# A change to a kernel

A Trainium2 kernel in raw Bass. Each change is traced through the code before it is run; then its result is given, and at the end why.

## The inputs

The reference program's inputs, by name, type and shape:

~~~text
L0_attn_x: float32 [2, 1024, 128]
L0_attn_miu_x: float32 [1, 1, 128]
L0_attn_lambda_: float32 [5, 1, 1, 128]
L0_attn_A_lora: float32 [128, 160]
L0_attn_B_lora: float32 [5, 32, 128]
L0_attn_td_miu: float32 [1, 1, 128]
L0_attn_td_A: float32 [128, 64]
L0_attn_td_B: float32 [64, 128]
L0_attn_u: float32 [2, 64]
L0_attn_Wr: float32 [128, 128]
L0_attn_Wk: float32 [128, 128]
L0_attn_Wv: float32 [128, 128]
L0_attn_Wg: float32 [128, 128]
L0_attn_Wo: float32 [128, 128]
L0_attn_gn_gamma: float32 [128]
L0_attn_gn_beta: float32 [128]
L0_ffn_router_w: float32 [128, 16]
L0_ffn_w1: float32 [16, 128, 256]
L0_ffn_b1: float32 [16, 256]
L0_ffn_w2: float32 [16, 256, 128]
L0_ffn_b2: float32 [16, 128]
L0_c: float32 [2, 128]
L0_wmod: float32 [128, 768]
L1_attn_Wq: float32 [128, 512]
L1_attn_Wk: float32 [128, 512]
L1_attn_Wv: float32 [128, 512]
L1_attn_Wo: float32 [512, 128]
L1_ffn_gate_w: float32 [8, 128]
L1_ffn_w1: float32 [8, 128, 704]
L1_ffn_w2: float32 [8, 704, 128]
L1_ffn_w3: float32 [8, 128, 704]
L1_c: float32 [2, 128]
L1_wmod: float32 [128, 768]
~~~

## The kernel

This version passes the check below. Parts that the changes do not touch are left out, as marked.

~~~python
from contextlib import ExitStack
import numpy as np
import concourse.bass as bass
from concourse import mybir
F32 = mybir.dt.float32
I32 = mybir.dt.int32
U32 = mybir.dt.uint32
ALU = mybir.AluOpType
ACT = mybir.ActivationFunctionType
AX = mybir.AxisListType
P = 128
BATCH, SEQ, C = 2, 1024, 128
# ... lines 13 to 15 left out
RW_HEADS, RW_DIM = 2, 64
LORA = 32
MIXES = 5
TD_RANK = 64
LEAF = 32
GN_EPS = 1e-5 * RW_HEADS
# ... lines 22 to 39 left out
def shape_constants():
# ... lines 41 to 46 left out
    parts["head2"] = (row // RW_DIM == col // RW_DIM)
# ... lines 48 to 51 left out
    s, t = row % LEAF, np.arange(LEAF)[None, :]
# ... lines 53 to 63 left out
    at, cols = {}, 0
    for name, a in parts.items():
        at[name] = (cols, cols + a.shape[1])
        cols += a.shape[1]
    return at, np.concatenate([np.asarray(a, np.float32) for a in parts.values()], axis=1)
CONST_AT, _ = shape_constants()
CONST_COLS = max(b for _, b in CONST_AT.values())
def bass_adaln_stack(nc, t, out):
    ctx = ExitStack()
    with ctx:
        def sb(name, shape, dt=F32):
            return ctx.enter_context(nc.sbuf_tensor(name, shape, dt))
        def sem(name):
            return ctx.enter_context(nc.semaphore(name))
# ... lines 78 to 87 left out
        quad = ctx.enter_context(nc.psum_tensor("quad", [P, 4, 512], F32))
        bank = [quad[:, i, :] for i in range(4)]
        bank.append(None)
        pair = ctx.enter_context(nc.psum_tensor("pair", [P, 1024], F32))
        bank[4] = ctx.enter_context(nc.psum_tensor("bank6", [P, 512], F32))
# ... lines 93 to 100 left out
        t["moe1_acc"] = nc.dram_tensor("moe1_acc", (BATCH * SEQ + P, C), F32, kind="Internal").ap()
# ... lines 102 to 110 left out
        with nc.cleanup_on_exit():
            rwkv_phase(nc, t, const, x_bc, eps_pow, mod_col, mod_row, bank, pair, cst, W0T, s_w0, mv0, rstd0, W1, s_w1, W2,
                       s_w2, sbw[:, 0], h_all, blank, s_fill)
        halves = [pair[:, 0:512], pair[:, 512:1024]]
        with nc.sbuf_tensor("hT_all", [P, TILES, P], F32) as hT_all:
            with nc.cleanup_on_exit():
                expert_phase(nc, t, x_sb, h_all, eps_pow, mod_row, mod_col, bank + halves, cst, hT_all)
            with nc.cleanup_on_exit():
                layer1_phase(nc, t, x_sb, x_bc, eps_pow, sbw[:, 1], mod_row, quad, bank, pair, cst, hT_all, W1, s_w1,
                             W2, s_w2, s_fill, blank, out)
def rwkv_parameters(t):
    return {
        "lamb": ([P, MIXES], t["lambda_cols"]),
# ... lines 124 to 128 left out
        "a_lora": ([P, MIXES * LORA], t["L0_attn_A_lora"]),
        "b_pad": ([P, MIXES, C], t["b_lora_rows"].rearrange("f k n -> k f n")),
# ... lines 131 to 134 left out
def setup_phase(nc, t, const, x_sb, eps_pow, mod_col, mod_row, sbw, bank, cst, W0T, s_w0, mv, rstd,
                blank):
    with ExitStack() as ctx:
        def sb(name, shape, dt=F32):
            return ctx.enter_context(nc.sbuf_tensor(name, shape, dt))
# ... lines 140 to 189 left out
        def _(dve):
# ... lines 191 to 207 left out
            for layer in range(2):
                dve.wait_ge(s_rows, layer + 1)
                rows = bank[1 + layer][:, :].rearrange("p (g b n) -> p g b n", g=2, b=BATCH)
# ... lines 211 to 213 left out
                dve.tensor_scalar(sgn[:, layer], rows, 0.0, 2.0, ALU.is_ge, ALU.mult).then_inc(s_clamp, 1)
# ... lines 215 to 220 left out
                                     in1=absr[:, :, :, :, :].rearrange("p l g b n -> p (l g b n)"),
                                     op0=ALU.add, op1=ALU.mult).then_inc(s_clamp, 1)
            for layer in range(2):
                srows = bank[3 + layer][:, :].rearrange("p (k b n) -> p k b n", k=2, b=BATCH)
                dve.tensor_scalar(sbw[:, layer, 0], srows[:, 0], 0.0, None, ALU.add).then_inc(s_clamp, 1)
                dve.tensor_scalar(sbw[:, layer, 1], srows[:, 1], 1.0, None, ALU.add).then_inc(s_clamp, 1)
            dve.wait_ge(s_clamp, 11)
            dve.wait_ge(s_colv, 4)
        @block.tensor
        def _(pe):
            pe.wait_ge(s_silu, 3)
            pe.wait_ge(s_wmod, 16)
            for layer in range(2):
                for n, part in enumerate((0, 1, 3, 4)):
                    at = (layer * 4 + n) * 2
                    last = pe.matmul(bank[0][:, at:at + 2], wmod[:, layer, part * C:(part + 1) * C],
                                     silu_c[:, layer, :], start=True, stop=True)
            last.then_inc(s_cols, 1)
            for layer in range(2):
                for g, part in enumerate((2, 5)):
                    for b in range(BATCH):
                        at = (g * 2 + b) * C
                        pe.matmul(bank[1 + layer][:, at:at + C], silu_c[:, layer, b:b + 1].to_broadcast([P, P]),
                                  wmod[:, layer, part * C:(part + 1) * C], start=True, stop=True)
                for k, part in enumerate((3, 4)):
                    for b in range(BATCH):
                        at = (k * 2 + b) * C
                        last = pe.matmul(bank[3 + layer][:, at:at + C], silu_c[:, layer, b:b + 1].to_broadcast([P, P]),
                                         wmod[:, layer, part * C:(part + 1) * C], start=True, stop=True)
                last.then_inc(s_rows, 1)
def rwkv_phase(nc, t, const, x_bc, eps_pow, mod_col, mod_row, bank, pair, cst, W0T, s_w0, mv, rstd, W1, s_w1, W2, s_w2, sbw,
               h_all, blank, s_fill):
    with ExitStack() as ctx:
        def sb(name, shape, dt=F32):
            return ctx.enter_context(nc.sbuf_tensor(name, shape, dt))
        def sem(name):
            return nc.alloc_semaphore(name)
        N = BATCH * P
        lamb, miu, td_miu, bonus, gamma, beta = (W0T[n] for n in ("lamb", "miu", "td_miu", "bonus", "gamma", "beta"))
        a_lora, b_pad, td_a, td_b, wT = (W0T[n] for n in ("a_lora", "b_pad", "td_a", "td_b", "wT"))
        xn = sb("xn", [P, BATCH, C])
        hT = sb("hT", [P, BATCH, P + 1])
# ... lines 263 to 269 stand in the diff
        rl1 = [sb(f"rl{m}", [P, N]) for m in range(1, LEVELS + 1)]
        kl1 = [sb(f"kl{m}", [P, N]) for m in range(1, LEVELS + 1)]
        tot1 = [sb(f"tot{m}", [P, N >> m]) for m in range(1, LEVELS + 1)]
        rls = [[sb(f"rl0_{q}", [P, N])] + rl1 for q in range(2)]
        kls = [[sb(f"kl0_{q}", [P, N])] + kl1 for q in range(2)]
        tots = [[sb(f"tot0_{q}", [P, N])] + tot1 for q in range(2)]
        rd = sb("rd", [P, N])
        kd = sb("kd", [P, N])
        vs = [sb(f"v_sb{q}", [P, BATCH, C]) for q in range(2)]
        eg = sb("eg", [P, N])
        gT = sb("gT", [P, N])
        prod = sb("prod", [P, 4, 160])
        leafs = sb("leafs", [P, 4, LEAF])
        att = sb("att", [P, 4, P])
        ktm = sb("ktm", [P, BATCH, P])
        state = sb("state", [P, BATCH, P])
        kv = sb("kv", [P, BATCH, P])
        gst = sb("gst", [P, 4, 6])
        gmv = sb("gmv", [P, 4, 2])
        grs = sb("grs", [P, 4])
        yn = sb("yn", [P, BATCH, C])
        zT = sb("zT", [P, BATCH, P])
        gated = sb("gated", [P, BATCH, C])
        s_zero = sem("s_zero")
        s_xn = sem("s_xn")
        s_xt = sem("s_xt")
        s_ht = sem("s_ht")
        s_dxa = sem("s_dxa")
        s_xm = sem("s_xm")
        s_lora = sem("s_lora")
        s_lh = sem("s_lh")
        s_mix = sem("s_mix")
        s_scaled = sem("s_scaled")
        s_xx = sem("s_xx")
        s_proj = sem("s_proj")
        s_td = sem("s_td")
        s_tw = sem("s_tw")
        s_ew = sem("s_ew")
        s_evac = sem("s_evac")
        s_diag = sem("s_diag")
        s_r = sem("s_r")
        s_k = sem("s_k")
        s_tot = sem("s_tot")
        s_rc = sem("s_rc")
        s_leafmm = sem("s_leafmm")
        s_prod = sem("s_prod")
        s_leaf = sem("s_leaf")
        s_att = sem("s_att")
        s_off = sem("s_off")
        s_ktT = sem("s_ktT")
        s_ktm = sem("s_ktm")
        s_kv = sem("s_kv")
        s_state = sem("s_state")
        s_gn = sem("s_gn")
        s_grs = sem("s_grs")
        s_yn = sem("s_yn")
        s_zt = sem("s_zt")
        s_z = sem("s_z")
        s_zg = sem("s_zg")
        s_o = sem("s_o")
        s_gate = sem("s_gate")
        s_gated = sem("s_gated")
        s_gT = sem("s_gT")
        s_iter = sem("s_iter")
        h_bc = h_all[:, :, :].rearrange("p (b c) n -> p b c n", b=BATCH)
        nst = sb("nst", [P, BATCH, 6])
        nmv = sb("nmv", [P, BATCH, 2])
        nrstd = sb("nrstd", [P, BATCH])
        s_nst, s_nrstd, s_nmod = sem("s_nst"), sem("s_nrstd"), sem("s_nmod")
        block = ctx.enter_context(nc.Block())
        flat = "p b n -> p (b n)"
        lv = [mm for mm in range(LEVELS)]
        def halves(a, m):
# ... lines 343 to 348 stand in the diff
                sp.dma_start(W1[n][:, :], t["L1_attn_W" + n]).then_inc(s_w1, 16)
            sp.dma_start(W1["o"][:, :, :], t["L1_attn_Wo"].rearrange("(j p) n -> p j n", p=P)).then_inc(s_w1, 16)
            w2e = W2[:, :].rearrange("p (e n) -> p e n", e=E1_LIVE)
            for u in range(3):
                a, w = u * 2 * P, min(2 * P, F1 - u * 2 * P)
                for k, n in enumerate(("w1", "w3")):
                    sp.dma_start(w2e[:, :, 2 * a + k * w:2 * a + (k + 1) * w],
                                 t["moe_" + n][:, :, a:a + w].rearrange("e k n -> k e n")).then_inc(s_w2, 16)
            for e in range(E1_LIVE):
                sp.dma_start(w2e[:, e, 2 * F1:2 * F1 + FULL1 * C].rearrange("p (f n) -> p f n", f=FULL1), t["moe_w2"][e, 0:FULL1 * P, :].rearrange("(f p) n -> p f n", p=P))\
                    .then_inc(s_w2, 16)
            sp.dma_start(w2e[0:TAIL1, :, 2 * F1 + FULL1 * C:], t["moe_w2"][:, FULL1 * P:F1, :].rearrange("e p n -> p e n"))\
                .then_inc(s_w2, 16)
            sp.dma_start(t["moe1_slots"].rearrange("(q p) n -> p q n", p=P),
                         blank[:, None, :].to_broadcast([P, SLOTS1 // P, PAY])).then_inc(s_fill, 16)
        LOADS = 16 * len(W0T)
        def start(eng, i):
            if not isinstance(i, int) or i:
                eng.wait_ge(s_state, i * 3)
            eng.wait_ge(s_gT, i + 1)
        def steps(eng, front, step, tail):
            front()
            step(0, 0, True, False)
            for j in range(0, CHUNKS // 2 - 1):
                step(j * 2 + 1, 1, True, True)
                step(j * 2 + 2, 0, True, True)
            step(CHUNKS - 1, 1, False, True)
            for part in tail:
                part(CHUNKS - 1, 1)
        @block.vector
        def _(dve):
            dve.wait_ge(s_w0, LOADS)
            dve.memset(state[:, :, :], 0.0).then_inc(s_zero, 1)
            dve.memset(att[:, :, :], 0.0).then_inc(s_zero, 1)
            dve.memset(hT[:, :, P:P + 1], 0.0).then_inc(s_zero, 1)
            dve.wait_ge(s_zero, 3)
            def norm(n):
                dve.tensor_copy(hT[:, :, 0:1], hT[:, :, P:P + 1]).then_inc(s_xn, 1)
                for b in range(BATCH):
                    dve.tensor_scalar(xn[:, b, :], x_bc[:, b, bass.ds(n, 1), :],
                                      mv[:, bass.ds(n + b * CHUNKS, 1), 0:1], rstd[:, bass.ds(n + b * CHUNKS, 1)],
                                      ALU.subtract, ALU.mult).then_inc(s_xn, 1)
            def lora_input(n):
                dve.wait_ge(s_dxa, n + 1)
                dve.scalar_tensor_tensor(out=xm[:, :, :], in0=dxa[:, :, :], scalar=miu[:, 0:1], in1=hT[:, :, 1:],
# ... lines 394 to 404 stand in the diff
                                         op1=ALU.mult).then_inc(s_gate, 1)
            def front():
                norm(0)
                lora_input(0)
                mix(0)
            y = bank[5][:, 0:N].rearrange("p (u n) -> p u n", u=4)
            def statistics(n, q):
                for u in range(4):
                    dve.bn_stats(gst[:, u, :], y[:, u, :]).then_inc(s_gn, 1)
                dve.wait_ge(s_gn, n * 8 + 4)
                dve.nop(nofuse=True)
                for u in range(4):
                    dve.bn_aggr(gmv[:, u, :], gst[:, u, :]).then_inc(s_gn, 1)
            def normalise(n, q):
                dve.wait_ge(s_grs, n * 2 + 2)
                for u in range(4):
                    dve.tensor_scalar(yn[:, u // 2, (u % 2) * RW_DIM:(u % 2 + 1) * RW_DIM], y[:, u, :], gmv[:, u, 0:1],
                                      grs[:, u:u + 1], ALU.subtract, ALU.mult).then_inc(s_yn, 1)
            def output(n, q):
                dve.wait_ge(s_o, n + 1)
                dve.wait_ge(s_iter, n + 1)
                dve.scalar_tensor_tensor(out=gated[:, :, :], in0=bank[4][:, 0:N].rearrange("p (b n) -> p b n", b=BATCH),
                                         scalar=0.5, in1=mod_row[:, 0, 0], op0=ALU.mult, op1=ALU.mult)\
                    .then_inc(s_gated, 1)
            def moe_input(n, q):
                dve.wait_ge(s_iter, n + 2)
                for b in range(BATCH):
                    dve.bn_stats(nst[:, b, :], x_bc[:, b, bass.ds(n, 1), :]).then_inc(s_nst, 1)
                dve.wait_ge(s_nst, n * 4 + 2)
                dve.nop(nofuse=True)
                for b in range(BATCH):
                    dve.bn_aggr(nmv[:, b, :], nst[:, b, :]).then_inc(s_nst, 1)
                dve.wait_ge(s_nst, n * 4 + 4)
                for b in range(BATCH):
                    dve.scalar_tensor_tensor(out=h_bc[:, b, bass.ds(n, 1), :], in0=x_bc[:, b, bass.ds(n, 1), :],
                                             scalar=nmv[:, b, 0:1], in1=sbw[:, 1, b:b + 1, :], op0=ALU.subtract,
                                             op1=ALU.mult).then_inc(s_nmod, 1)
                dve.wait_ge(s_nrstd, n * 2 + 2)
                dve.wait_ge(s_nmod, n * 4 + 2)
                for b in range(BATCH):
                    hn = h_bc[:, b, bass.ds(n, 1), :]
                    dve.scalar_tensor_tensor(out=hn, in0=hn, scalar=nrstd[:, b:b + 1], in1=sbw[:, 0, b:b + 1, :],
                                             op0=ALU.mult, op1=ALU.add).then_inc(s_nmod, 1)
            def step(i, q, prepare, tail):
                rl, kl, tot = rls[q], kls[q], tots[q]
# ... lines 450 to 454 left out
                rh, kh = halves(rl[0], 0), halves(kl[0], 0)
# ... lines 456 to 459 left out
                for m in lv:
# ... lines 461 to 466 left out
                    dve.tensor_tensor(halves(rl[m + 1], m)[:, :, 1], halves(rl[m], m)[:, :, 1],
# ... lines 468 to 479 left out
                scores = pair[:, :].rearrange("p (u n) -> p u n", u=4)
# ... lines 481 to 484 left out
                dve.tensor_reduce(leafs[:, :, :], prod[:, :, :].rearrange("p u (l n) -> p u n l", n=LEAF), AX.X,
                                  ALU.add).then_inc(s_leaf, 1)
                dve.wait_ge(s_leaf, i + 1)
                for k in range(4):
                    rows = slice(k * LEAF, (k + 1) * LEAF)
                    dve.tensor_copy(att[rows, :, rows], leafs[rows, :, :]).then_inc(s_att, 1)
# ... lines 491 to 501 left out
        def _(pool):
            pool.sem_inc(s_iter, 1)
            def difference(n):
                pool.wait_ge(s_ht, n * 2 + 2)
                pool.wait_ge(s_xn, n * 3 + 1)
                pool.tensor_tensor(dxa[:, :, :], hT[:, :, 0:P], hT[:, :, 1:], ALU.subtract).then_inc(s_dxa, 1)
            def mix(n):
                for f in range(MIXES):
                    pool.wait_ge(s_scaled, n * MIXES + (f + 1))
                    pool.tensor_tensor(xx[:, f], xx[:, f], hT[:, :, 1:], ALU.add).then_inc(s_xx, 1)
# ... lines 512 to 527 left out
                pool.tensor_tensor(x_bc[:, :, bass.ds(n, 1), :], x_bc[:, :, bass.ds(n, 1), :],
                                   gated[:, :, None, :], ALU.add).then_inc(s_iter, 1)
            def moe_deviation(n, q):
                pool.wait_ge(s_nst, n * 4 + 4)
                pool.nop(nofuse=True)
                pool.tensor_scalar(nrstd[:, :], nmv[:, :, 1], LN_EPS, None, ALU.add).then_inc(s_nrstd, 1)
                pool.wait_ge(s_nrstd, n * 2 + 1)
                pool.tensor_tensor(nrstd[:, :], nrstd[:, :], eps_pow[:, 0:BATCH], ALU.pow).then_inc(s_nrstd, 1)
            def step(i, q, prepare, tail):
                kl, tot = kls[q], tots[q]
                start(pool, i)
                for m in lv:
                    if m:
                        pool.wait_ge(s_tot, i * LEVELS + m)
                        pool.wait_ge(s_k, i * LEVELS + m)
                        pool.wait_ge(s_rc, i * 2 * LEVELS + 2 * m)
                    pool.tensor_tensor(halves(kl[m + 1], m)[:, :, 0], halves(kl[m], m)[:, :, 0],
                                       per(tot[m], m)[:, :, 1:2].to_broadcast([P, N >> (m + 1), 1 << m]),
                                       ALU.mult).then_inc(s_k, 1)
                    if prepare and m == 1:
                        difference(i + 1)
                    if tail and m == 0:
                        deviation(i - 1, 1 - q)
                    if tail and m == 2:
                        gated_heads(i - 1, 1 - q)
                if tail:
                    add(i - 1, 1 - q)
                if prepare:
                    mix(i + 1)
                if tail:
                    moe_deviation(i - 1, 1 - q)
            steps(pool, front, step, (deviation, gated_heads, add, moe_deviation))
            pool.wait_ge(s_iter, CHUNKS + 1)
        @block.scalar
        def _(act):
            act.wait_ge(s_w0, LOADS)
            def modulate(n):
                act.wait_ge(s_xt, n + 1)
                act.wait_ge(s_xn, n * 3 + 1)
                for b in range(BATCH):
                    act.activation(hT[:, b, 1:], bank[1][:, b * P:(b + 1) * P], ACT.Identity,
                                   bias=mod_col[:, 0, 0, b:b + 1], scale=mod_col[:, 0, 1, b:b + 1]).then_inc(s_ht, 1)
# ... lines 570 to 576 stand in the diff
            def take_k_v(n, q):
                act.wait_ge(s_proj, n * 3 + 1)
                act.activation(kls[q][0][:, :], bank[2][:, 0:N], ACT.Copy).then_inc(s_evac, 1)
                act.activation(vs[q][:, :, :], bank[2][:, N:2 * N].rearrange("p (b n) -> p b n", b=BATCH),
                               ACT.Copy).then_inc(s_evac, 1)
            def take_decay_r_g(n, q):
                act.wait_ge(s_td, n * 2 + 2)
                act.activation(ew[:, :], bank[1][:, N:2 * N], ACT.Exp, bias=td_miu[:, 0:1]).then_inc(s_ew, 1)
                act.wait_ge(s_ew, n * 2 + 1)
                act.activation(tots[q][0][:, :], ew[:, :], ACT.Exp, scale=-1.0).then_inc(s_ew, 1)
                act.wait_ge(s_proj, n * 3 + 2)
                act.activation(rls[q][0][:, :], bank[3][:, 0:N], ACT.Copy).then_inc(s_evac, 1)
                act.wait_ge(s_proj, n * 3 + 3)
                act.activation(eg[:, :], bank[0][:, N:2 * N], ACT.Tanh, scale=0.5).then_inc(s_gT, 1)
            def front():
                modulate(0)
                lora_tanh(0)
                decay_tanh(0)
                take_k_v(0, 0)
                take_decay_r_g(0, 0)
            def scale_heads(n, q):
                act.wait_ge(s_zt, n + 1)
                act.activation(zT[:, :, :], bank[4][:, N:2 * N].rearrange("p (b n) -> p b n", b=BATCH), ACT.Identity,
                               bias=beta[:, 0:1], scale=gamma[:, 0:1]).then_inc(s_z, 1)
            def step(i, q, prepare, tail):
                rl, kl = rls[q], kls[q]
                start(act, i)
                for m in lv:
                    if m:
                        act.wait_ge(s_r, i * LEVELS + m)
                        act.wait_ge(s_k, i * LEVELS + m)
                        act.wait_ge(s_rc, i * 2 * LEVELS + 2 * m)
                    act.activation(halves(rl[m + 1], m)[:, :, 0], halves(rl[m], m)[:, :, 0],
                                   ACT.Copy).then_inc(s_rc, 1)
                    act.activation(halves(kl[m + 1], m)[:, :, 1], halves(kl[m], m)[:, :, 1],
                                   ACT.Copy).then_inc(s_rc, 1)
                    if prepare and m == 0:
                        modulate(i + 1)
                    if tail and m == 1:
                        scale_heads(i - 1, 1 - q)
                    if prepare and m == 3:
                        lora_tanh(i + 1)
                act.wait_ge(s_ktT, i + 1)
                act.activation(ktm[:, :, :], bank[4][:, 0:N].rearrange("p (b n) -> p b n", b=BATCH),
                               ACT.Copy).then_inc(s_ktm, 1)
                if prepare:
                    decay_tanh(i + 1)
                    take_k_v(i + 1, 1 - q)
                scores = pair[:, :].rearrange("p (u n) -> p u n", u=4)
                act.wait_ge(s_leaf, i + 1)
                act.activation(att[0:64, :, 64:128], scores[0:64, :, 160:224], ACT.Copy).then_inc(s_off, 1)
                act.activation(att[0:32, :, 32:64], scores[0:32, :, 224:256], ACT.Copy).then_inc(s_off, 1)
                act.activation(att[64:96, :, 96:128], scores[64:96, :, 224:256], ACT.Copy).then_inc(s_off, 1)
                if prepare:
                    take_decay_r_g(i + 1, 1 - q)
            steps(act, front, step, (scale_heads,))
        @block.tensor
        def _(pe):
            pe.wait_ge(s_w0, LOADS)
            def transpose_x(n):
                pe.wait_ge(s_xn, n * 3 + 3)
                for b in range(BATCH):
                    last = pe.transpose(bank[1][:, b * P:(b + 1) * P], xn[:, b, :], cst("ident"))
                last.then_inc(s_xt, 1)
# ... lines 641 to 658 stand in the diff
                          stop=True).then_inc(s_td, 1)
                pe.wait_ge(s_xx, n * MIXES + 3)
                pe.matmul(bank[2][:, 0:N], wT[:, 0, :], xx[:, 1].rearrange(flat), start=True, stop=True)
                for b in range(BATCH):
                    last = pe.matmul(bank[2][:, N + b * P:N + (b + 1) * P], xx[:, 2, b, :], wT[:, 1, :], start=True,
                                     stop=True)
                last.then_inc(s_proj, 1)
                pe.wait_ge(s_tw, n + 1)
                pe.matmul(bank[1][:, N:2 * N], td_b[:, :], tw[:, :], start=True, stop=True).then_inc(s_td, 1)
                pe.wait_ge(s_xx, n * MIXES + 4)
                pe.matmul(bank[3][:, 0:N], wT[:, 2, :], xx[:, 3].rearrange(flat), start=True,
                          stop=True).then_inc(s_proj, 1)
                pe.wait_ge(s_xx, n * MIXES + 5)
                pe.matmul(bank[0][:, N:2 * N], wT[:, 3, :], xx[:, 4].rearrange(flat), start=True,
                          stop=True).then_inc(s_proj, 1)
            def front():
                transpose_x(0)
                lora(0)
                mix(0)
                project(0)
            def leaf_scores(slot, k_op, r_op):
                for u in range(4):
                    h, b = u // 2, u % 2
                    rows = slice(h * RW_DIM, (h + 1) * RW_DIM)
                    for k in range(4):
                        cols = slice(b * P + k * LEAF, b * P + (k + 1) * LEAF)
                        pe.matmul(pair[k * LEAF:(k + 1) * LEAF, u * 256 + slot * LEAF:u * 256 + (slot + 1) * LEAF],
                                  k_op[rows, cols], r_op[rows, cols], start=True, stop=True,
                                  tile_position=(h * RW_DIM, k * LEAF))
            def transpose_heads(n, q):
                pe.wait_ge(s_yn, n * 4 + 4)
                for b in range(BATCH):
                    last = pe.transpose(bank[4][:, N + b * P:N + (b + 1) * P], yn[:, b, :], cst("ident"))
                last.then_inc(s_zt, 1)
            def keep_busy(count):
                for _ in range(count):
                    pe.matmul(bank[4][:, 0:N], cst("ident"), const[:, 0:N], start=True, stop=True)
            def output(n, q):
                pe.wait_ge(s_zg, n + 1)
                for b in range(BATCH):
                    last = pe.matmul(bank[4][:, b * P:(b + 1) * P], zT[:, b, :], wT[:, 4, :], start=True, stop=True)
                last.then_inc(s_o, 1)
            def step(i, q, prepare, tail):
                rl, kl, v_sb = rls[q], kls[q], vs[q]
                if tail:
                    keep_busy(5)
                start(pe, i)
                if prepare:
                    transpose_x(i + 1)
                if tail:
                    keep_busy(2)
                pe.wait_ge(s_diag, i * 4 + 4)
                pe.nop(nofuse=True)
                leaf_scores(0, kd, rd)
                for m in (1, 2, 3, 4):
                    pe.wait_ge(s_r, i * LEVELS + m)
                    pe.wait_ge(s_k, i * LEVELS + m)
                    pe.wait_ge(s_rc, i * 2 * LEVELS + 2 * m)
                    pe.nop(nofuse=True)
                    leaf_scores(m, kl[m], rl[m])
                    if tail and m == 1:
                        keep_busy(2)
                        transpose_heads(i - 1, 1 - q)
                    if prepare and m == 2:
                        lora(i + 1)
                    if tail and m == 3:
                        output(i - 1, 1 - q)
                if prepare:
                    mix(i + 1)
                pe.wait_ge(s_r, i * LEVELS + 6)
# ... lines 729 to 745 stand in the diff
                pe.wait_ge(s_rc, i * 2 * LEVELS + 14)
                if tail:
                    pe.wait_ge(s_gated, i)
                for b in range(BATCH):
                    last = pe.transpose(bank[4][:, b * P:(b + 1) * P], kl[7][:, b * P:(b + 1) * P], cst("ident"))
                last.then_inc(s_ktT, 1)
                if prepare:
                    project(i + 1)
                pe.wait_ge(s_att, i * 4 + 4)
                pe.wait_ge(s_off, i * 3 + 3)
                for b in range(BATCH):
                    pe.matmul(bank[5][:, b * P:(b + 1) * P], rl[7][:, b * P:(b + 1) * P], state[:, b, :],
                              start=True, stop=False, skip_group_check=True)
                    for h in range(RW_HEADS):
                        pe.matmul(bank[5][:, b * P + h * RW_DIM:b * P + (h + 1) * RW_DIM], att[:, h * BATCH + b, :],
                                  v_sb[:, b, h * RW_DIM:(h + 1) * RW_DIM], start=False, stop=True,
                                  skip_group_check=True)
                pe.wait_ge(s_ktm, i + 1)
                for b in range(BATCH):
                    last = pe.matmul(bank[5][:, N + b * P:N + (b + 1) * P], ktm[:, b, :], v_sb[:, b, :], start=True,
                                     stop=True, skip_group_check=True)
                last.then_inc(s_kv, 1)
            steps(pe, front, step, (transpose_heads, output))
def expert_phase(nc, t, x_sb, h_all, eps_pow, mod_row, mod_col, bank, cst, hT_all):
    with ExitStack() as ctx:
        def sb(name, shape, dt=F32):
            return ctx.enter_context(nc.sbuf_tensor(name, shape, dt))
        def sem(name):
            return nc.alloc_semaphore(name)
        GROUP = 4
        NG = TILES // GROUP
        DEPTH = len(bank)
        HALF = DEPTH // 2
        ROUNDS = SLOT_TILES // DEPTH
        FILLS = SLOTS * C // (P * 1024)
        router = sb("router", [P, E0])
        zero = sb("zero", [P, 1024])
        st = sb("r_st", [P, TILES, 6])
        mv = sb("r_mv", [P, TILES, 2])
        rstd = sb("r_rstd", [P, TILES])
        hT = [sb(f"r_hT{g}", [P, GROUP, P]) for g in range(NG)]
# ... lines 787 to 821 left out
        s_scaled, s_added, s_nst = sem("e_s_scaled"), sem("e_s_added"), sem("e_s_nst")
# ... lines 823 to 868 left out
        def _(pool):
# ... lines 870 to 882 left out
            for g in range(NG):
                part = slice(g * GROUP, (g + 1) * GROUP)
# ... lines 885 to 911 left out
        def _(dve):
# ... lines 913 to 927 left out
            flat = "p e c -> p (e c)"
            dve.tensor_tensor_scan(incl[:, :, :].rearrange(flat), cst("restart"), oh[:, :, :].rearrange(flat), 0.0,
# ... lines 930 to 982 left out
            for g in range(NG):
# ... lines 984 to 990 left out
                part = slice(g * GROUP, (g + 1) * GROUP)
# ... lines 992 to 1063 left out
def layer1_phase(nc, t, x_sb, x_bc, eps_pow, sbw, mod_row, quad, bank, pair, cst, hT_all, W, s_w1, W2, s_w2, s_fill,
                 blank, out):
    with ExitStack() as ctx:
        def sb(name, shape, dt=F32):
            return ctx.enter_context(nc.sbuf_tensor(name, shape, dt))
# ... lines 1069 to 1073 left out
        D = HL_DIM
# ... lines 1075 to 1087 left out
        proj, token, left, right = pair[:, 0:512], pair[:, 512:1024], bank[4], bank[5]
# ... lines 1089 to 1150 left out
        up, most, rest = bank[0:3], bank[3], pair[:, 0:2 * P]
        turned = pair[:, 512:512 + P]
# ... lines 1153 to 1161 left out
        def live(i, k, d, last=UNITS):
# ... lines 1163 to 1178 left out
        def routed(i, k, at):
            if k % PER != at:
                return None
            m = i + k // PER - (1 if at >= 3 else 2)
            return m if not isinstance(m, int) or m >= 0 else None
        def head(h):
            return slice(h * D, (h + 1) * D)
        WIDTH = (2 * P, 2 * P, F1 - 4 * P)
        @block.tensor
        def _(pe):
# ... lines 1189 to 1202 left out
            def project(i, k):
# ... lines 1204 to 1206 left out
                cols = slice(j * P, (j + 1) * P)
# ... lines 1208 to 1238 left out
            def products(i, k):
# ... lines 1240 to 1242 left out
                if live(i, k, 1):
                    q = unit(i, k, 1)[1]
                    for a in range(2):
                        for h in H:
                            last = pe.matmul(quad[:, h, a * P:(a + 1) * P], qk[q][head(h), 1 - a, :],
                                             qk[q][head(h), a, :], start=True, stop=True, tile_position=(h * D, 0))
                if live(i, k, -1):
                    q = unit(i, k, -1)[1]
                    pe.wait_ge(s_ac, now + 1)
                    for h in H:
                        last = pe.matmul(quad[:, h, 2 * P:3 * P], qk[q][head(h), 0, :], aT[q][head(h), :], start=True,
                                         stop=True, tile_position=(h * D, 0))
                if last is not None:
                    last.then_inc(s_row, 1)
            def from_states(i, k):
# ... lines 1258 to 1263 left out
                if live(i, k, 0):
                    for h in H:
                        pe.matmul(left[head(h), 0:P], states[k][head(h), 2 * D:3 * D], qk[k][head(h), 1, :],
                                  start=True, stop=False, tile_position=(h * D, h * D), skip_group_check=True)
                if live(i, k, -2):
                    q = unit(i, k, -2)[1]
                    for part, of in ((2, aT[q][:, :]), (1, qk[q][:, 0, :])):
                        for h in H:
                            pe.matmul(left[head(h), P:2 * P], states[q][head(h), part * D:(part + 1) * D],
                                      of[head(h), :], start=(part == 2 and not live(i, k, 0)), stop=False,
                                      tile_position=(h * D, h * D), skip_group_check=True)
                if live(i, k, 0):
# ... lines 1276 to 1281 left out
                    for h in H:
                        pe.matmul(right[head(h), 0:P], states[k][head(h), 0:D], qk[k][head(h), 0, :], start=True,
                                  stop=False, tile_position=(h * D, h * D), skip_group_check=True)
# ... lines 1285 to 1292 left out
            def from_chunk(i, k):
                new, old = masked[(k - 1) % 4], masked[(k - 3) % 4]
                if live(i, k, 0):
                    for h in H:
                        last = pe.matmul(left[head(h), 0:P], vt[k][:, head(h)], new[:, h, P:2 * P], start=False,
                                         stop=True, tile_position=(0, h * D), skip_group_check=True)
                if live(i, k, -2):
                    q = unit(i, k, -2)[1]
                    for h in H:
                        pe.matmul(left[head(h), P:2 * P], vt[q][:, head(h)], new[:, h, 2 * P:3 * P], start=False,
                                  stop=False, tile_position=(0, h * D), skip_group_check=True)
                    for h in H:
                        last = pe.matmul(left[head(h), P:2 * P], kg[q][:, 1, head(h)], old[:, h, 0:P], start=False,
                                         stop=True, tile_position=(0, h * D), skip_group_check=True)
# ... lines 1307 to 1311 left out
                if live(i, k, 0):
                    for h in H:
                        last = pe.matmul(right[head(h), 0:P], kg[k][:, 0, head(h)], new[:, h, 0:P], start=False,
                                         stop=True, tile_position=(0, h * D), skip_group_check=True)
                if live(i, k, -2, LAST):
                    q = unit(i, k, -2)[1]
                    for h in H:
                        pe.matmul(right[head(h), P:P + 2 * D], kqt[q][:, 0, head(h)], kg[q][:, :, head(h)],
                                  start=False, stop=True, tile_position=(0, h * D), skip_group_check=True)
                    for h in H:
                        last = pe.matmul(right[head(h), P + 2 * D:P + 3 * D], kqt[q][:, 1, head(h)],
                                         vt[q][:, head(h)], start=False, stop=True, tile_position=(0, h * D),
# ... lines 1324 to 1490 left out
        def _(dve):
# ... lines 1492 to 1565 left out
            def step(i, k):
# ... lines 1567 to 1581 left out
                for at, part in ((3, stats), (4, centre), (5, normalise), (7, logits), (0, top2)):
                    m = routed(i, k, at)
# ... lines 1584 to 1638 left out
            def hidden(i, k, u):
                dve.wait_ge(f_sa, (i * U + k) * 3 + (u + 1))
                at, w = u * 2 * P, WIDTH[u]
                dve.tensor_tensor(hh[k][:, at:at + w], sa[u][:, 0:w], up[u][:, w:2 * w], ALU.mult).then_inc(f_hh, 1)
# ... lines 1643 to 1771 left out
                    .then_inc(f_add, 16)
            for i in range(0, ROUNDS):
                for k in R:
                    select(i, k)
                    scatter(i, k)
            pool.wait_ge(f_add, 16 * TILES1 + 16)
        @block.sync
        def _(sp):
            sp.dma_start(gate[:, :], t["gate_cols"]).then_inc(s_gate, 16)
            rows = t["moe1_acc"][0:BATCH * SEQ, :].rearrange("(b c p) n -> b p c n", b=BATCH, p=P)
            for i in range(0, CHUNKS):
                for b in range(BATCH):
                    sp.wait_ge(s_x, i * BATCH + (b + 1 + BATCH))
                    sp.nop(nofuse=True)
                    sp.dma_start(rows[b][:, bass.ds(i, 1), :], x_bc[:, b, bass.ds(i, 1), :]).then_inc(s_acc, 16)
            sp.wait_ge(s_table, 1)
            def rows_of(i):
                return [sp.value_load(row_of[0:1, bass.ds(i * U + k, 1)], min_val=0, max_val=SLOTS1 - P) for k in R]
            def load(k, row):
                sp.dma_start(xg[k][:, :], t["moe1_slots"][bass.ds(row, P), :]).then_inc(f_x[k], 16)
            ahead = rows_of(0)
            for q in range(2):
                sp.wait_ge(r_sent[q], CHUNKS // 2 * 64)
            for k, row in enumerate(ahead):
                load(k, row)
            for i in range(0, ROUNDS - 1):
                following = rows_of(i + 1)
                for k in R:
                    sp.wait_ge(f_y, i * U + (k + 3))
                    sp.nop(nofuse=True)
                    load(k, following[k])
            sp.wait_ge(f_add, 16 * TILES1 + 16)
            whole = "(q r) n -> q (r n)"
            sp.dma_start(out.rearrange("b s n -> (b s) n").rearrange(whole, q=P),
                         t["moe1_acc"][0:BATCH * SEQ, :].rearrange(whole, q=P)).then_inc(f_out, 16)
            sp.wait_ge(f_out, 16)
def kernel(**inputs):
    import concourse.bacc as _bacc
    from concourse.bass_utils import run_bass_kernel_spmd as _run
    a = {k: np.asarray(v) for k, v in inputs.items()}
    A = {n: a["L0_attn_" + n] for n in ("miu_x", "lambda_", "A_lora", "B_lora", "td_miu", "td_A", "td_B", "u",
                                        "Wr", "Wk", "Wv", "Wg", "Wo", "gn_gamma", "gn_beta")}
# ... lines 1814 to 1820 stand in the diff
        "c_cols": np.stack([a["L0_c"].T, a["L1_c"].T], axis=1),
        "wmod": np.stack([a["L0_wmod"], a["L1_wmod"]]),
        "miu_col": A["miu_x"].reshape(C, 1),
        "lambda_cols": A["lambda_"].reshape(MIXES, C).T,
        "td_miu_col": A["td_miu"].reshape(C, 1),
        "u_col": A["u"].reshape(C, 1),
        "gn_gamma_col": A["gn_gamma"].reshape(C, 1),
        "gn_beta_col": A["gn_beta"].reshape(C, 1),
        "L0_attn_A_lora": A["A_lora"],
        "b_lora_rows": b_rows,
        "L0_attn_td_A": A["td_A"],
        "L0_attn_td_B": A["td_B"],
        "rwkv_wT": np.stack([A[n].T for n in ("Wk", "Wv", "Wr", "Wg", "Wo")]),
    }
    w1, b1, w2 = a["L0_ffn_w1"], a["L0_ffn_b1"], a["L0_ffn_w2"]
    host["experts0"] = np.concatenate([w1, w2.reshape(E0, 2, P, C).transpose(0, 2, 1, 3).reshape(E0, P, 2 * C),
                                       b1.reshape(E0, 2, P).transpose(0, 2, 1), a["L0_ffn_b2"][:, :, None]], axis=2)
    host["L0_ffn_router_w"] = a["L0_ffn_router_w"]
    for n in ("Wq", "Wk", "Wv", "Wo"):
        host["L1_attn_" + n] = a["L1_attn_" + n]
    host["gate_cols"] = a["L1_ffn_gate_w"][:E1_LIVE].T
    for n in ("w1", "w3", "w2"):
        host["moe_" + n] = a["L1_ffn_" + n][:E1_LIVE]
    nc = _bacc.Bacc("TRN2", target_bir_lowering=False, num_devices=1)
    arrays, t = {}, {}
    for name, v in host.items():
        v = np.ascontiguousarray(v)
        arrays[f"in_{name}_dram"] = v
        t[name] = nc.dram_tensor(f"in_{name}_dram", v.shape, mybir.dt.from_np(v.dtype), kind="ExternalInput").ap()
    for name in ("slots_in", "slots_out"):
        t[name] = nc.dram_tensor(name, (SLOTS, C), F32, kind="Internal").ap()
    out = nc.dram_tensor("out_0_dram", (BATCH, SEQ, C), F32, kind="ExternalOutput").ap()
    bass_adaln_stack(nc, t, out)
    r = _run(nc, [arrays], core_ids=[0])
    return r.results[0]["out_0_dram"]
~~~

## The check

Each version is built for the chip and then run in the instruction-level simulator with its race detector on. The run must end, and the outputs must be finite and agree with the reference within bounds. A version can fail by a data race, a semaphore race, a deadlock, NaN or inf, wrong values, a read of memory that it has not written, or a refusal by the build. The simulator fills memory that was never written with NaN and refuses most reads of bytes that still belong to an earlier tile. The race detector takes semaphore waits and drains, with what follows from them, as order. Queue order serves between TensorE's matmuls and transposes, except in the row-tile case below; on another engine it does not order a compute instruction's write after an earlier compute instruction's read, whatever the distance. It also counts as data races, when nothing orders them, two engines on one PSUM bank and 32-partition quadrant, reads included; two matmuls from different row tiles of one tiling mode into one bank and quadrant; and two Pool instructions in which different Q7 cores both read or both write the same 16 partitions, the cores being counted from each operand's start partition. A wait on an engine's compute instruction covers its earlier compute instructions. Most reads of SBUF or PSUM bytes last written under another tensor's name are refused, padding included.

## Change 1, to the kernel above

~~~diff
--- before.py
+++ after.py
@@ -263,7 +263,7 @@
         dxa = sb("dxa", [P, BATCH, P])
         xm = sb("xm", [P, BATCH, P])
         lh = sb("lh", [P, N])
-        lh4 = sb("lh4", [LORA, N])
+        lh4 = sb("lh4", [P, N])
         xx = sb("xx", [P, MIXES, BATCH, P])
         tw = sb("tw", [TD_RANK, N])
         ew = sb("ew", [P, N])
@@ -343,6 +343,9 @@
             return a[:, :].rearrange("p (k h e) -> p k h e", h=2, e=1 << m)
         def per(a, m):
             return a[:, :].rearrange("p (k h) -> p k h", h=2)
+        def mixed(f):
+            at = N if f == 3 else 0
+            return bank[(1, 2, 3, 0, 0)[f]][:, at:at + N]
         @block.sync
         def _(sp):
             for n in "qkv":
@@ -394,11 +397,9 @@
                                          op0=ALU.mult, op1=ALU.add).then_inc(s_xm, 1)
             def mix(n):
                 for f in range(MIXES):
-                    if f % 2 == 0:
-                        dve.wait_ge(s_mix, n * 3 + (f // 2 + 1))
-                    at = N if f == 4 else f % 2 * N
-                    src = bank[(2, 3, 0)[f // 2]][:, at:at + N].rearrange("p (b n) -> p b n", b=BATCH)
-                    dve.scalar_tensor_tensor(out=xx[:, f], in0=src, scalar=lamb[:, f:f + 1], in1=dxa[:, :, :],
+                    if f in (0, 4):
+                        dve.wait_ge(s_mix, n * 2 + f // 4 + 1)
+                    dve.scalar_tensor_tensor(out=xx[:, f], in0=mixed(f).rearrange("p (b n) -> p b n", b=BATCH), scalar=lamb[:, f:f + 1], in1=dxa[:, :, :],
                                              op0=ALU.add, op1=ALU.mult).then_inc(s_scaled, 1)
             def gate(n):
                 dve.scalar_tensor_tensor(out=gT[:, :], in0=eg[:, :], scalar=1.0, in1=bank[0][:, N:2 * N], op0=ALU.add,
@@ -570,7 +571,8 @@
             def lora_tanh(n):
                 act.wait_ge(s_lora, n + 1)
                 act.activation(lh[:, :], bank[1][:, 0:N], ACT.Tanh).then_inc(s_lh, 1)
-                act.activation(lh4[:, :], bank[1][0:LORA, N:2 * N], ACT.Tanh).then_inc(s_lh, 1)
+                rows = slice(3 * LORA, 4 * LORA)
+                act.activation(lh4[rows, :], bank[1][rows, N:2 * N], ACT.Tanh).then_inc(s_lh, 1)
             def decay_tanh(n):
                 act.wait_ge(s_td, n * 2 + 1)
                 act.activation(tw[:, :], bank[1][0:TD_RANK, 0:N], ACT.Tanh).then_inc(s_tw, 1)
@@ -641,18 +643,20 @@
             def lora(n):
                 pe.wait_ge(s_xm, n + 1)
                 pe.matmul(bank[1][:, 0:N], a_lora[:, 0:P], xm[:, :, :].rearrange(flat), start=True, stop=True)
-                pe.matmul(bank[1][0:LORA, N:2 * N], a_lora[:, P:P + LORA], xm[:, :, :].rearrange(flat),
-                          start=True, stop=True).then_inc(s_lora, 1)
+                pe.matmul(bank[1][3 * LORA:4 * LORA, N:2 * N], a_lora[:, P:P + LORA], xm[:, :, :].rearrange(flat),
+                          start=True, stop=True, tile_position=(0, 3 * LORA)).then_inc(s_lora, 1)
             def mix(n):
                 pe.wait_ge(s_lh, n * 2 + 2)
-                for f in range(4):
-                    mm = pe.matmul(bank[2 + f // 2][:, f % 2 * N:(f % 2 + 1) * N], b_pad[:, f, :], lh[:, :],
-                                   start=True, stop=True)
-                    if f % 2:
-                        mm.then_inc(s_mix, 1)
                 if not isinstance(n, int) or n:
                     pe.wait_ge(s_gate, n)
-                pe.matmul(bank[0][:, N:2 * N], b_pad[0:LORA, 4, :], lh4[:, :], start=True, stop=True).then_inc(s_mix, 1)
+                for f in range(4):
+                    rows = slice(f * LORA, (f + 1) * LORA)
+                    last = pe.matmul(mixed(f), b_pad[rows, f, :], lh[rows, :], start=True, stop=True,
+                                     tile_position=(f * LORA, 0))
+                last.then_inc(s_mix, 1)
+                rows = slice(3 * LORA, 4 * LORA)
+                pe.matmul(mixed(4), b_pad[rows, 4, :], lh4[rows, :], start=True, stop=True,
+                          tile_position=(3 * LORA, 0)).then_inc(s_mix, 1)
             def project(n):
                 pe.wait_ge(s_xx, n * MIXES + 1)
                 pe.matmul(bank[1][0:TD_RANK, 0:N], td_a[:, :], xx[:, 0].rearrange(flat), start=True,
@@ -729,17 +733,20 @@
                 pe.wait_ge(s_k, i * LEVELS + 6)
                 pe.wait_ge(s_rc, i * 2 * LEVELS + 12)
                 pe.nop(nofuse=True)
-                for u in range(4):
-                    h, b = u // 2, u % 2
-                    rows = slice(h * RW_DIM, (h + 1) * RW_DIM)
+                for b in range(BATCH):
                     for k in (0, 2):
                         s0 = b * P + k * LEAF
-                        pe.matmul(pair[k * LEAF:(k + 1) * LEAF, u * 256 + 224:u * 256 + 256],
-                                  kl[5][rows, s0:s0 + LEAF], rl[5][rows, s0 + LEAF:s0 + 2 * LEAF], start=True,
-                                  stop=True, tile_position=(h * RW_DIM, k * LEAF))
-                    last = pe.matmul(pair[0:64, u * 256 + 160:u * 256 + 224], kl[6][rows, b * P:b * P + 64],
-                                     rl[6][rows, b * P + 64:b * P + 128], start=True, stop=True,
-                                     tile_position=(h * RW_DIM, 0))
+                        for h in range(RW_HEADS):
+                            rows, at = slice(h * RW_DIM, (h + 1) * RW_DIM), (h * BATCH + b) * 256
+                            pe.matmul(pair[k * LEAF:(k + 1) * LEAF, at + 224:at + 256],
+                                      kl[5][rows, s0:s0 + LEAF], rl[5][rows, s0 + LEAF:s0 + 2 * LEAF], start=True,
+                                      stop=True, tile_position=(h * RW_DIM, k * LEAF))
+                for b in range(BATCH):
+                    for h in range(RW_HEADS):
+                        rows, at = slice(h * RW_DIM, (h + 1) * RW_DIM), (h * BATCH + b) * 256
+                        last = pe.matmul(pair[0:64, at + 160:at + 224], kl[6][rows, b * P:b * P + 64],
+                                         rl[6][rows, b * P + 64:b * P + 128], start=True, stop=True,
+                                         tile_position=(h * RW_DIM, 0))
                 last.then_inc(s_leafmm, 1)
                 pe.wait_ge(s_k, i * LEVELS + 7)
                 pe.wait_ge(s_r, i * LEVELS + 7)
@@ -1814,7 +1821,7 @@
     b_rows = np.zeros((MIXES, P, C), np.float32)
     for f in range(4):
         b_rows[f, f * LORA:(f + 1) * LORA] = A["B_lora"][f]
-    b_rows[4, 0:LORA] = A["B_lora"][4]
+    b_rows[4, 3 * LORA:4 * LORA] = A["B_lora"][4]
     host = {
         "const": shape_constants()[1],
         "L0_attn_x": a["L0_attn_x"],
~~~

### Trace

1. Hunks in order.
   - `lh4` grows from `[LORA, N]` to `[P, N]` in SBUF.
   - A new `mixed(f)` maps f to `bank[(1, 2, 3, 0, 0)[f]]`, with columns from N when f is 3 and from 0 otherwise.
   - DVE `mix` reads `mixed(f)` and waits on `s_mix` only at f = 0 and 4, two counts per trip instead of three.
   - ACT `lora_tanh` moves the `lh4` part to partitions 96..127 of bank 1 and of `lh4`.
   - PE `lora` writes the fifth projection at partitions 96..127. PE `mix` uses 32-row tiles, and its `s_gate` wait comes before all five matmuls.
   - The last score matmuls into `pair` are reordered from u-major to b, k, h.
   - Host `b_rows[4]` moves to rows 96..127.

2. `lh4` space and writers. At N = 256 the tile is 1 KiB per partition. The Bass notes give a tile with fewer partitions the same bytes on all 128, so nothing grows. ACT writes `lh4[rows, :]` with rows 96..127, and PE reads `lh4[rows, :]` with the same slice. The rows 0..95 that nobody writes are never read. This closes.

3. Fifth projection. `a_lora[:, P:P + LORA]` has M = 32 and K = 128. The output starts at partition 96 with `tile_position=(0, 3 * LORA)`, so the column tile matches the output start, as the Trainium skill's TensorE page requires. ACT reads `bank[1][rows, N:2 * N]` at partitions 96..127 after `s_lora`, whose increment sits on the later of the two matmuls. `s_lh` still gains 2 per trip: 2 at n = 0, 16 at n = 7, matching `n * 2 + 2`. The host rows for f = 4 also move to 96..127. The values agree.

4. Operands of PE `mix`. For f = 0..3 the rows are 0..31, 32..63, 64..95 and 96..127, and `tile_position=(f * LORA, 0)` equals the SBUF start of both `b_pad` and `lh`. The dropped rows of `b_pad` were zeros, since `np.zeros` fills them and only rows f*32.. are set, so the sums are unchanged. Can different row tiles meet in one bank? f = 0, 1 and 2 use row tiles 0, 32 and 64 in banks 1, 2 and 3. f = 3 and 4 both use row tile 96 in bank 0. No two row tiles share a bank, so TensorE against itself is clean.

5. Old contents of those banks. For `mix(i + 1)` in step i, PE has passed `eng.wait_ge(s_gT, i + 1)`. ACT's reads of banks 1, 2, 3 and 0 in `take_k_v(i)` and `take_decay_r_g(i)` come before that increment. Bank 1 is also read by `lora_tanh(i + 1)`, closed by `pe.wait_ge(s_lh, n * 2 + 2)`. DVE's `gate(i)` read of bank 0 is closed by `pe.wait_ge(s_gate, n)` with n = i + 1. That wait now also precedes f = 0..3. Could the move form a cycle? Before the change the fifth matmul already needed `gate(i)`, and DVE's loop holds no `gate` between its f's. If `gate` stood after `mix` on DVE, the old code would have hung at f = 4, so no new cycle appears.

6. Later overwrites by `project`. Bank 1 is rewritten after `s_xx` reaches n*5 + 1, which follows DVE's f = 0 read through `s_scaled`. Bank 2 is rewritten after n*5 + 3, past f = 1. Bank 3 waits for n*5 + 4, past f = 2. Bank 0 waits for n*5 + 5, past f = 3 and f = 4. These close.

7. `s_mix` counts. PE increments after f = 3 and again after f = 4. DVE's line is `dve.wait_ge(s_mix, n * 2 + f // 4 + 1)`. At n = 0 it waits for 1 and then 2; at n = 3 for 7 and 8; at n = 7 for 15 and 16. The first value covers matmuls 0..3, since matmuls complete in program order. Does it leave anything in flight that touches what DVE reads next?

8. Bank of f = 3 against bank of f = 4. `bank = [quad[:, i, :] ...]` with 512 fp32 columns is exactly 2 KiB, one PSUM bank. `mixed(3)` is `bank[0][:, 256:512]` and `mixed(4)` is `bank[0][:, 0:256]`: disjoint bytes, same bank, all four quadrants. PE issues f = 4 straight after f = 3, with only `last.then_inc(s_mix, 1)` between and no wait. At n = 0, once `s_mix` is 1, DVE runs f = 0, 1, 2 and 3 with no further wait, and its f = 3 read of bank 0 needs only that count. The f = 4 matmul raises `s_mix` to 2, which DVE looks at only before f = 4. So the write of `mixed(4)` and the read of `mixed(3)` have no order between them in either direction.

9. Could another wait order that pair? On PE's side, f = 4 reads `lh4`, and its waits `s_lh` and `s_gate` both came earlier; neither follows DVE's f = 3. On DVE's side, f = 1, 2 and 3 carry no wait. The earlier waits, such as `s_dxa` in `lora_input`, precede the matmuls. Three DVE operations stand between in time, but elapsed time is not order. The old layout kept f = 3 in bank 3 and f = 4 alone in bank 0, with a wait before f = 4. The Trainium skill's PSUM page says a TensorE write and a VectorE read on one bank and quadrant collide even at disjoint columns. The pair stays open on every trip, from `front()` on.

10. Reordered `pair` matmuls. `at = (h * BATCH + b) * 256` equals the old `u * 256`. h = 0 gives columns 0..511 and h = 1 gives 512..1023, so row tile 0 stays in the first bank and row tile 64 in the second. `last` is still the final matmul, and `s_leafmm` gains 1. This closes.

11. Weighing. Values, counts, tile positions and space hold. The one fault is the unordered bank 0 pair, PE writing `mixed(4)` while DVE may read `mixed(3)`, first reached in `mix(0)`. The check counts two engines on one bank and quadrant as a data race, reads included, and it does not need overlapping bytes. The forecast is a data race reported on bank 0.

Verdict before the run: it fails with a data race (chance of passing: 6 in 100).

### Result

The version failed with a data race.

~~~text
PsumBankConflict: PSUM bank conflict (core 0): DVE READ(quad) and the earlier PE WRITE(quad) both use PSUM bank 0, partitions 0-31, and nothing orders them: the earlier instruction is PE instruction #33 and engine DVE is only synchronized with PE instructions through #32.
Prior Instruction I-1970 :  PE Matmult out=[dt.float32@quad_set:[[2048, 128], [1, 256]]] in=[dt.float32@lh4_set+24576:[[256, 32], [1, 256]], dt.float32@b_pad_set+61952:[[640, 32], [1, 128]]] start_tensor_calc=True stop_tensor_calc=True tile_size=(32, 128) tile_position=(96, 0)  update:S[s_mix]++1
Current Instruction I-242 : DVE TensorScalarPtr out=[dt.float32@xx_set+768:[[1280, 128], [1, 256]]] in=[dt.float32@quad_set+256:[[2048, 128], [1, 256]], dt.float32@lamb_set+3:[[5, 128], [1, 1]], dt.float32@dxa_set:[[256, 128], [1, 256]]] op0=AluOpType.add reverse0=False op1=AluOpType.mult reverse1=False apply_transpose=False is_tensor_scalar_addr=False is_scalar_tensor_tensor=True is_tensor_tensor_scan=False negate_second_output=False  update:S[s_scaled]++1
~~~

## Trying a fix

Step 8 found it: PE instruction #33 is the `mixed(4)` matmul (`lh4_set`, `quad_set`, bank 0); I-242 is DVE's f = 3 read (`quad_set+256`, `lamb_set+3`), ordered only through #32. DVE must take the second `s_mix` count before f = 3, which keeps the bank layout.

~~~diff
--- before.py
+++ after.py
@@ -398,6 +398,6 @@
             def mix(n):
                 for f in range(MIXES):
-                    if f in (0, 4):
-                        dve.wait_ge(s_mix, n * 2 + f // 4 + 1)
+                    if f in (0, 3):
+                        dve.wait_ge(s_mix, n * 2 + f // 3 + 1)
                     dve.scalar_tensor_tensor(out=xx[:, f], in0=mixed(f).rearrange("p (b n) -> p b n", b=BATCH), scalar=lamb[:, f:f + 1], in1=dxa[:, :, :],
                                              op0=ALU.add, op1=ALU.mult).then_inc(s_scaled, 1)
~~~

DVE waits for `n * 2 + 1` at f = 0 and `n * 2 + 2` at f = 3, so both bank 0 matmuls finish before either bank 0 read. The fifth matmul needs nothing from DVE's f = 3, so no cycle appears, and the totals stay. PE's next bank 0 write follows `s_xx` at n * 5 + 5. The remaining risk is a second fault in lines left out or in the reordered scores; none shows in the printed code. Chance of passing: 91 in 100.

The patched version passed the check.

The run confirms that the wait moved to f = 3 orders the bank 0 pair; the patched version was not run on a chip. It cures the fault, keeps the bank layout and gives up only the overlap of DVE's f = 3 read with PE's fifth matmul, which one bank forbids. "DVE must take the second `s_mix` count" is too strong: PE could instead raise a single `s_mix` count per trip, on the fifth matmul, with DVE waiting for that count (`n + 1`) before f = 0. That would keep the bank layout too.

## Why change 1 failed

The deciding rule comes from the check and the Trainium skill's PSUM page: two engines on one bank and quadrant conflict, reads included, even at disjoint columns. In the kernel before change 1, `mix` wrote bank 0 only for f = 4, and a count of its own preceded DVE's read of it.

On a chip the PSUM page reports `PSUM_COLLISION` and wrong read data if the two overlap in time; whether they would overlap here was not run.

The trace in hindsight. The forecast before the first run was right. Steps 8 and 9 decided it: the first found the shared bank with `s_mix` raised between the two matmuls, the second checked that no other wait orders the pair.

Step 9's count holds too: after the wait at f = 0, DVE runs f = 0, 1 and 2 before f = 3, which is three, and the step rightly adds that elapsed time is not order. The recounts of `s_mix` in step 7 hold: 1 and 2, 7 and 8, 15 and 16. Step 5 reasoned about DVE's order of `gate` and `mix` without seeing the lines that call them, which are left out. The patched version passed, so no deadlock arises there.

To carry over. When matmul outputs are moved so that two share a PSUM bank and quadrant, check that each matmul into it is ordered, before or after, against each access to it by another engine, even where the columns are disjoint. A count raised between the two matmuls orders only the first of them before the read that it releases.
